# A change to a kernel

A Trainium2 kernel in raw Bass. Each change is traced through the code before it is run; then its result is given, and at the end why.

## The inputs

From the reference program:

~~~python
kernel_name = 'mk_adaln_d2_jaxref_r8_57b593'
~~~

The reference program's inputs, by name, type and shape:

~~~text
L0_attn_hidden_states: float32 [4, 256, 256]
L0_attn_W_qkvz: float32 [256, 12288]
L0_attn_W_ba: float32 [256, 64]
L0_attn_conv_w: float32 [8192, 4]
L0_attn_dt_bias: float32 [32]
L0_attn_A_log: float32 [32]
L0_attn_norm_weight: float32 [128]
L0_attn_W_out: float32 [4096, 256]
L0_ffn_wq_gate: int32 [704, 256]
L0_ffn_s_gate: float32 [704]
L0_ffn_wq_up: int32 [704, 256]
L0_ffn_s_up: float32 [704]
L0_ffn_wq_down: int32 [256, 704]
L0_ffn_s_down: float32 [256]
L0_c: float32 [4, 256]
L0_wmod: float32 [256, 1536]
L1_attn_wq: float32 [256, 256]
L1_attn_wk: float32 [256, 256]
L1_attn_wv: float32 [256, 256]
L1_attn_wo: float32 [256, 256]
L1_ffn_factors: float32 [8, 256, 256]
L1_ffn_bias: float32 [256]
L1_c: float32 [4, 256]
L1_wmod: float32 [256, 1536]
~~~

## The kernel

This version passes the check below. Parts that the changes do not touch are left out, as marked.

~~~python
import concourse.bass as bass
from concourse import mybir
from contextlib import ExitStack
import numpy as np
F32 = mybir.dt.float32
BF16 = mybir.dt.bfloat16
F32R = mybir.dt.float32r
I32 = mybir.dt.int32
ALU = mybir.AluOpType
ACT = mybir.ActivationFunctionType
AX = mybir.AxisListType
B, T, D = 4, 256, 256
P = 128
NC = T // P
NT = B * NC
KC = D // P
NKH, R = 16, 2
NVH = NKH * R
DK = 128
CW = 2 * DK + 2 * R * DK
# ... lines 21 to 26 stand in the diff
HREM = HID - (HT - 1) * P
NH1, HD = 16, 16
RANK = 8
MODS = 6
def build(nc, x_d, wqkvz_d, wba_d, convw_d, dtb_d, alog_d, nw_d, wout_d, wg_d, sg_d, wu_d, su_d, wd_d, sd_d,
# ... lines 32 to 34 left out
    def sem(name):
        if name not in sems:
            sems[name] = outer.enter_context(nc.semaphore(name))
        return sems[name]
    def wait(eng, name, value):
        if isinstance(value, int) and value <= 0:
            return
        eng.wait_ge(sem(name), value)
# ... lines 43 to 49 left out
    with outer:
        def sb(name, shape, dt=F32, ctx=outer):
            return ctx.enter_context(nc.sbuf_tensor(name, shape, dt))
# ... lines 53 to 60 stand in the diff
        hT = sb("hT", [P, KC, B * T])
        eye = sb("eye", [P, T])
# ... lines 63 to 67 left out
        mhalf = sb("mhalf", [P, NT])
# ... lines 69 to 96 left out
        def ln_scalar(act, i, layer, shift, scale):
            for b in range(B):
                act.wait_ge(sem("ln_tr"), i * B + b + 1)
                for k in range(KC):
                    nc.scalar.activation(hT[:, k, b * T:(b + 1) * T], bank[b % 2][:, k * T:(k + 1) * T],
                                         ACT.Identity, bias=modT[:, layer, shift * KC + k, b:b + 1],
                                         scale=modT[:, layer, scale * KC + k, b:b + 1]).then_inc(sem("ln_hT"), 1)
# ... lines 104 to 109 left out
        with ExitStack() as s0:
# ... lines 111 to 165 left out
            def _(dve):
# ... lines 167 to 170 left out
                for l in range(2):
                    dve.wait_ge(sem("mod_tr"), l + 1)
                    half = MODS * KC * B // 2
# ... lines 174 to 198 left out
                src = mrow[:].rearrange("b l (g n) -> b (l g) n", g=2)[:, :, 2 * D:3 * D]
# ... lines 200 to 241 left out
        acc = xn
        with ExitStack() as s1:
            rqk = sb("rqk", [P, KC, 2 * DK], ctx=s1)
            rvz = sb("rvz", [P, KC, 2 * R * DK], ctx=s1)
            wqk = [[sb(f"wqk_{part}{p}", [P, KC, 2 * DK], F32R, ctx=s1) for part in ("hi", "lo")] for p in range(2)]
            wvz = [[sb(f"wvz_{part}{p}", [P, KC, 2 * R * DK], F32R, ctx=s1) for part in ("hi", "lo")] for p in range(2)]
            wo = [sb(f"wo{p}", [P, R, D], ctx=s1) for p in range(2)]
            alb = [sb("alb0", [P, R, B * T], ctx=s1)[:], x[:].rearrange("p t d -> p (t d)").rearrange("p (r n) -> p r n", r=R)]
# ... lines 250 to 268 stand in the diff
            Dm = sb("Dm", [SLOTS, BLK, BLK], ctx=s1)
# ... lines 270 to 292 stand in the diff
            LEAD_QK, LEAD_GRAM, LEAD_VZ = 2 * B, 2 * B - 1, 3
            NG = NKH * B
# ... lines 295 to 307 left out
                        wait(nc.tensor, "bp", at(kh, b, 4))
# ... lines 309 to 318 left out
                wait(nc.tensor, "bp", at(kh, b, 4))
# ... lines 320 to 328 left out
                last.then_inc(sem("gram"), 1)
# ... lines 330 to 349 left out
            def pe_vt(kh, p, b):
# ... lines 351 to 353 left out
                for c in range(NC):
                    for h in range(R):
                        n = c * R + h
                        last = nc.tensor.transpose(bVT[:, n * P:(n + 1) * P], sv[b % 2][:, h, c * P:(c + 1) * P], ident)
                last.then_inc(sem("vt"), 1)
# ... lines 359 to 405 stand in the diff
                    o = bO[:, (c * R + h) * P:(c * R + h + 1) * P]
                    last = nc.tensor.matmul(o, block_of(p, b, h, 0, 0, c), Y[:, 0, h, :], start=True, stop=(c == 0))
                    if c == 1:
                        last = nc.tensor.matmul(o, block_of(p, b, h, 0, 1, 1), Y[:, 1, h, :], start=False, stop=True)
                last.then_inc(sem("o"), 1)
            def pe_ot(kh, p, b):
                wait(nc.tensor, "ogn", at(kh, b, 4, 4))
                v = at(kh, b, 2, 8)
                wait(nc.tensor, "vs", min(v, 2 * NG) if isinstance(v, int) else v)
                for h in range(R):
                    for c in range(NC):
                        n = h * NC + c
                        last = nc.tensor.transpose(bOT[:, n * P:(n + 1) * P], ogn[:, c, h, :], ident)
                last.then_inc(sem("ot"), 1)
# ... lines 420 to 427 stand in the diff
                    last = nc.tensor.matmul(bF[:, c * D:(c + 1) * D], OTs[:, h, c, :], wo[p][:, h, :],
# ... lines 429 to 431 left out
            def beside(kh, p, b, n):
                k2, b2 = shift(kh, b, n)
# ... lines 434 to 473 stand in the diff
                wait(nc.scalar, "silu_" + name, at(kh, b, 1))
                for t in range(2):
                    nc.scalar.activation(dst[:, t, :], bk[:, t * T:(t + 1) * T], ACT.Copy,
                                         scale=cw[p][:, first + t, TAPS - 1:TAPS]).then_inc(sem("tap0_" + name), 1)
            def act_silu_qk(kh, p, b):
                wait(nc.scalar, "conv_qk", at(kh, b, 6, 6))
                wait(nc.scalar, "gram", at(kh, b, 1, -1))
# ... lines 481 to 483 left out
                nc.scalar.activation(sqq[b % 2][:], sqk[b % 2][:], ACT.Square).then_inc(sem("square_qk"), 1)
            def act_silu_z(kh, p, b):
                wait(nc.scalar, "z_mm", at(kh, b, 1, 1))
                nc.scalar.activation(zs[:, b].rearrange("p c n -> p (c n)"), bZ[:], ACT.Silu).then_inc(sem("silu_z"), 1)
            def act_silu_v(kh, p, b):
                wait(nc.scalar, "conv_v", at(kh, b, 6, 6))
                wait(nc.scalar, "vt", at(kh, b, 1, -1))
# ... lines 491 to 522 stand in the diff
                nc.scalar.activation(wqk[p][0][:], rqk[:], ACT.Copy).then_inc(sem("wqk_high"), 1)
            def act_split_vz(kh, p):
                wait(nc.scalar, f"vz_in{p}", (kh - p) * 16 + 32)
                wait(nc.scalar, "z_mm", at(kh - 1, 0, 1))
                nc.scalar.activation(wvz[p][0][:], rvz[:], ACT.Copy).then_inc(sem("wvz_high"), 1)
            def act_turn(kh):
                wait(nc.scalar, "t_step", (kh + 1) * NTS)
                wait(nc.scalar, "t_out1", kh * 32)
                nc.scalar.activation(Tt[:], Tn[:].rearrange("s j i -> s i j"), ACT.Copy).then_inc(sem("t_turned"), 1)
            def act_ots(kh, p, b):
                wait(nc.scalar, "ot", at(kh, b, 1, 1))
                wait(nc.scalar, "f", at(kh, b, 1))
                nc.scalar.activation(OTs[:].rearrange("p h c t -> p (h c t)"), bOT[:], ACT.Copy).then_inc(sem("ots"), 1)
            def act_step(kh, p, b):
# ... lines 537 to 562 stand in the diff
                        wait(nc.vector, "tap0_" + name, at(kh, b, 2, 2))
                    else:
                        wait(nc.vector, "conv_" + name, at(kh, b, 6, 2 * (s - 2) + t + 1))
                    nc.vector.scalar_tensor_tensor(dst[:, t, s:T], bk[:, t * T:(t + 1) * T - s],
                                                   cw[p][:, first + t, TAPS - 1 - s:TAPS - s], dst[:, t, s:T],
                                                   ALU.mult, ALU.add).then_inc(sem("conv_" + name), 1)
# ... lines 569 to 582 left out
            def dve_split_vz(kh, p):
                wait(nc.vector, "wvz_high", kh + 1)
                nc.vector.tensor_tensor(wvz[p][1][:], rvz[:], wvz[p][0][:].bitcast(F32), ALU.subtract).then_inc(sem("wvz_split"), 1)
# ... lines 586 to 590 left out
            def dve_bet(kh, p):
                src = beta[:, :, kh * R:kh * R + R] if isinstance(kh, int) else beta[:, :, bass.ds(kh * R, R)]
# ... lines 593 to 606 stand in the diff
                                        ALU.mult).then_inc(sem("cj"), 1)
            def dve_bp(kh, p, b, h, g1=bG1):
# ... lines 609 to 612 left out
                nc.vector.scalar_tensor_tensor(BP[p][:, b, h, :, 0:T], g1[:].rearrange("p (x t) -> p x t", x=2), cj[i][:, 0, h:h + 1],
# ... lines 614 to 642 stand in the diff
                wait(nc.vector, "acc", at(kh, b, 1, 1 - B))
                nc.vector.tensor_tensor(a, a, bF[:], ALU.add).then_inc(sem("acc"), 1)
            def dve_step(kh, p, b):
                qk, gram, vz, last = (beside(kh, p, b, n) for n in (LEAD_QK, LEAD_GRAM, LEAD_VZ, -1))
                def taps_qk(n):
                    if qk:
                        dve_tap(*qk, "qk", bQK, cqk, 0, n)
                def taps_v(n):
                    if vz:
# ... lines 652 to 699 stand in the diff
            def pool_inverse_start(kh):
                wait(nc.gpsimd, "t_out0", kh * 32)
                wait(nc.gpsimd, "t_turned", kh)
                pool_step_done(nc.gpsimd.memset(Tn[:], 0.0), kh * NTS + 1)
# ... lines 704 to 711 stand in the diff
                    pool_step_done(nc.gpsimd.tensor_tensor(t, Dm[:, j, j + 1:BLK].unsqueeze(2).broadcast_to([SLOTS, r, c]),
                                                           Tn[:, j, 0:c].unsqueeze(1).broadcast_to([SLOTS, r, c]), ALU.mult),
                                   kh * NTS + 2 * j + 3)
# ... lines 715 to 727 stand in the diff
                    pool_inverse(kh + 1, *SPLIT[b])
            def sp_load_qk(kh):
                p = kh % 2
                wait(nc.sync, "wqk_split", kh)
                wait(nc.sync, "conv_qk", at(kh - 1, 0, 6))
                wait(nc.sync, "scan", at(kh - 1, 0, 4))
                nc.sync.dma_start(rqk[:], wqkvz_d[:, kh * CW:kh * CW + 2 * DK].rearrange("(k p) n -> p k n", p=P)).then_inc(sem(f"qk_in{p}"), 16)
                nc.sync.dma_start(cw[p][:, 0:2, :], convw_d[0:2 * NKH * P].rearrange("(x g p) s -> p x g s", x=2, p=P)[:, :, kh, :])\
                    .then_inc(sem(f"qk_in{p}"), 16)
                nc.sync.dma_start(alb[p].rearrange("p r t -> p (r t)"),
                                  alpha_dr[kh * R:(kh + 1) * R, :].rearrange("(o r) t -> o (r t)", o=1).broadcast_to([P, R * B * T]))\
                    .then_inc(sem(f"qk_in{p}"), 16)
            def sp_load_vz(kh):
# ... lines 741 to 743 left out
                nc.sync.dma_start(rvz[:], wqkvz_d[:, kh * CW + 2 * DK:(kh + 1) * CW].rearrange("(k p) n -> p k n", p=P)).then_inc(sem(f"vz_in{p}"), 16)
                nc.sync.dma_start(cw[p][:, 2:4, :], convw_d.rearrange("(g p) s -> p g s", p=P)[:, 2 * NKH + kh * R:2 * NKH + (kh + 1) * R, :])\
                    .then_inc(sem(f"vz_in{p}"), 16)
# ... lines 747 to 780 stand in the diff
                sp.dma_start(nw[:], nw_d.rearrange("(p o) -> p o", o=1)).then_inc(sem("nw_in"), 16)
                sp_load_qk(0)
                sp_load_vz(0)
                sp_load_qk(1)
# ... lines 785 to 803 stand in the diff
            @block.tensor
            def _(pe):
                pe.wait_ge(sem("const1"), 1)
                for g in range(LEAD_QK):
# ... lines 808 to 814 left out
                    if 0 <= g - B < LEAD_VZ:
# ... lines 816 to 818 left out
                            pe_z(0, 0, b, c)
# ... lines 820 to 829 stand in the diff
                    pe_f(NKH - 1, 1, B - 1, c)
            @block.scalar
            def _(act):
# ... lines 833 to 846 left out
                        act_silu_v(0, 0, b)
# ... lines 848 to 857 stand in the diff
                act_ots(NKH - 1, 1, B - 1)
            @block.vector
# ... lines 860 to 865 stand in the diff
                    kh, b = divmod(g, B)
# ... lines 867 to 880 left out
                    if 0 <= g - B < LEAD_VZ:
                        for n in range(1, TAPS):
                            dve_tap(0, 0, b, "v", bV, cv, 2, n)
# ... lines 884 to 922 stand in the diff
            g = gates[:, layer, m, b, :].unsqueeze(1).broadcast_to([P, NC, D])
# ... lines 924 to 1048 left out
        with ExitStack() as s3:
# ... lines 1050 to 1097 left out
            def _(dve):
# ... lines 1099 to 1102 left out
                for n in range(2 * 2 * KC):
                    th, i, m = n // 4, n // 2 % 2, n % 2
                    src, cols = bank[4 + n % 4][:], slice(th * 512, (th + 1) * 512)
# ... lines 1106 to 1348 left out
~~~

## The check

Each version is built for the chip and then run in the instruction-level simulator with its race detector on. The run must end, and the outputs must be finite and agree with the reference within bounds. A version can fail by a data race, a semaphore race, a deadlock, NaN or inf, wrong values, a read of memory that it has not written, or a refusal by the build. The simulator fills memory that was never written with NaN and refuses most reads of bytes that still belong to an earlier tile.

## Change 1, to the kernel above

~~~diff
--- before.py
+++ after.py
@@ -21,6 +21,7 @@
 TAPS = 4
 BLK = 32
 NBLK = P // BLK
+HALF = P // 2
 SLOTS = NC * NBLK * B * R
 HID = 704
 HT = (HID + P - 1) // P
@@ -53,8 +54,8 @@
         bank = [outer.enter_context(nc.psum_tensor(f"bank{i}", [P, 512], F32)) for i in range(8)]
         alpha_dr = nc.dram_tensor("alpha_scratch", [NVH, B * T], F32, kind="Internal").ap()
         gates_dr = nc.dram_tensor("gates_scratch", [2 * 2, B, D], F32, kind="Internal").ap()
-        blkin_dr = nc.dram_tensor("blk_in_scratch", [NC, NBLK, B * R, BLK, BLK], F32, kind="Internal").ap()
-        tinv_dr, ttin_dr = (nc.dram_tensor(name, [NBLK, B, NC, R, BLK, BLK], F32, kind="Internal").ap()
+        blkin_dr = nc.dram_tensor("blk_in_scratch", [B, NBLK, NC, R, BLK, BLK], F32, kind="Internal").ap()
+        tinv_dr, ttin_dr = (nc.dram_tensor(name, [B, NBLK, NC, R, BLK, BLK], F32, kind="Internal").ap()
                             for name in ("tinv_scratch", "tinv_t_scratch"))
         x = sb("x", [P, NT, D])
         xn = sb("xn", [P, NT, D])
@@ -250,19 +251,17 @@
             cw = [sb(f"cw{p}", [P, 4, TAPS], ctx=s1) for p in range(2)]
             bet = [sb(f"bet{p}", [P, NT, R], ctx=s1) for p in range(2)]
             nw = sb("nw", [P, 1], ctx=s1)
-            negoff = sb("negoff", [P, P], ctx=s1)
             ones = sb("ones", [P, 1], ctx=s1)
-            npow = sb("npow", [P, 4], ctx=s1)
-            nscale = sb("nscale", [P, 4], ctx=s1)
+            npow = sb("npow", [P, 8], ctx=s1)
             cqk = sb("cqk", [P, 2, T], ctx=s1)
             sqk = [sb(f"sqk{i}", [P, 2, T], ctx=s1) for i in range(2)]
             sqq = [sb(f"sqq{i}", [P, 2, T], ctx=s1) for i in range(2)]
             cv = sb("cv", [P, R, T], ctx=s1)
             sv = [sb(f"sv{i}", [P, R, T], ctx=s1) for i in range(2)]
-            nrm = [sb(f"nrm{i}", [P, 4], ctx=s1) for i in range(2)]
+            pin = [sb(f"pin{i}", [P, 8], ctx=s1) for i in range(2)]
             rcn = [sb(f"rcn{i}", [P, 2], ctx=s1) for i in range(2)]
             cj = [sb(f"cj{i}", [P, NC, R], ctx=s1) for i in range(2)]
-            vsc = [sb(f"vsc{p}", [P, B, 4], ctx=s1) for p in range(2)]
+            vsc = [sb(f"vsc{p}", [P, B, 8], ctx=s1) for p in range(2)]
             E1 = sb("E1", [P, R, T], ctx=s1)
             E2 = sb("E2", [P, R, P], ctx=s1)
             BP = [sb(f"BP{p}", [P, B, R, 2, T + P], ctx=s1) for p in range(2)]
@@ -270,23 +269,20 @@
             Tn = sb("Tn", [SLOTS, BLK, BLK], ctx=s1)
             Tt = sb("Tt", [SLOTS, BLK, BLK], ctx=s1)
             tmp = sb("tmp", [SLOTS, 256], ctx=s1)
-            T32 = sb("T32", [P, B, NC * R, P], ctx=s1)
-            W32 = sb("W32", [P, B, NC * R, P], ctx=s1)
+            U = sb("U", [P, B, NC * R, HALF], ctx=s1)
+            UT = sb("UT", [P, B, NC * R, P], ctx=s1)
+            A1 = sb("A1", [P, 2 * NC * R, BLK], ctx=s1)
+            A2 = sb("A2", [P, 2 * NC * R, HALF], ctx=s1)
             zs = hT[:].rearrange("p k n -> p (k n)").rearrange("p (b c n) -> p b c n", b=B, c=NC)
             Vs = sb("Vs", [P, B, NC, R, DK], ctx=s1)
-            MTs = sb("MTs", [P, NC, R, P], ctx=s1)
-            xs = sb("xs", [P, 3, R, DK], ctx=s1)
             R2 = sb("R2", [P, R, DK], ctx=s1)
             Y = sb("Y", [P, NC, R, DK], ctx=s1)
-            og = [sb(f"og{i}", [P, NC, R, DK], ctx=s1) for i in range(2)]
+            og = [sb(f"og{i}", [P, NC, R, DK + 1], ctx=s1) for i in range(2)]
             ogn = sb("ogn", [P, NC, R, DK], ctx=s1)
-            junk = sb("junk", [P, DK], ctx=s1)
-            ss = sb("ss", [P, 4], ctx=s1)
-            sse = sb("sse", [P, 4], ctx=s1)
-            ro = sb("ro", [P, 4], ctx=s1)
+            junk = sb("junk", [P, DK + 1], ctx=s1)
             OTs = sb("OTs", [P, R, NC, P], ctx=s1)
-            bQK, bG2, bV, bZ, bVT, bMT, bX, bO = bank
-            bG1, bOT, bF = bQK, bVT, bMT
+            bQK, bG2, bV, bZ, bVT, bF, bX, bO = bank
+            bG1, bOT, bU = bQK, bVT, bO
             NTS = 2 + 2 * (BLK - 1)
             def at(kh, b, per, k=0):
                 return kh * (B * per) + (b * per + k)
@@ -359,47 +355,61 @@
             def block_of(p, b, h, x, c, i):
                 o = i * P if c == 0 else T
                 return BP[p][:, b, h, x, o:o + P]
-            def pe_mt(kh, p, b):
-                wait(nc.tensor, f"t_in0{b}", (kh + 1) * 64)
-                wait(nc.tensor, "acc", at(kh, b, 1, -1))
-                for c in range(NC):
-                    for h in range(R):
-                        last = nc.tensor.matmul(bMT[:, (c * R + h) * P:(c * R + h + 1) * P], T32[:, b, c * R + h, :],
-                                                block_of(p, b, h, 1, c, c), start=True, stop=True)
-                last.then_inc(sem("mt"), 1)
-            def pe_half(kh, b, n):
+            def pe_merge(kh, p, g, stage):
+                n = 2 * kh + g
+                if stage == 0:
+                    wait(nc.tensor, "u_zero", 1)
+                    for b in (2 * g, 2 * g + 1):
+                        wait(nc.tensor, f"t_in0{b}", (kh + 1) * 48)
+                        wait(nc.tensor, f"t_in1{b}", (kh + 1) * 64)
+                    wait(nc.tensor, "og", at(kh, g, 2))
+                else:
+                    wait(nc.tensor, "u_evac", n * 6 + (1, 4, 5)[stage - 1])
+                for i in range(2):
+                    b = 2 * g + i
+                    for m in range(NC * R):
+                        c, h = divmod(m, R)
+                        s = i * NC * R + m
+                        low = BP[p][:, b, h, 1, (T if c else 0):(T if c else 0) + P]
+                        o32, o64 = slice(s * BLK, (s + 1) * BLK), slice(s * HALF, (s + 1) * HALF)
+                        l1 = slice(256 + s * BLK, 256 + (s + 1) * BLK)
+                        if stage == 0:
+                            nc.tensor.matmul(bU[32:64, o32], low[0:32, 32:64], U[0:32, b, m, 0:32], start=True, stop=True)
+                            last = nc.tensor.matmul(bU[96:128, o32], low[64:96, 96:128], U[64:96, b, m, 0:32], start=True, stop=True)
+                        elif stage == 1:
+                            nc.tensor.matmul(bU[0:32, l1], A1[32:64, s, :], UT[32:64, b, m, 32:64], start=True, stop=True)
+                            nc.tensor.matmul(bU[64:96, l1], A1[96:128, s, :], UT[96:128, b, m, 96:128], start=True, stop=True)
+                            last = nc.tensor.matmul(bU[32:64, l1], UT[32:64, b, m, 32:64], A1[32:64, s, :], start=True, stop=True)
+                        elif stage == 2:
+                            last = nc.tensor.matmul(bU[64:128, o64], low[0:64, 64:128], U[0:64, b, m, :], start=True, stop=True)
+                        else:
+                            last = nc.tensor.matmul(bU[0:64, o64], A2[64:128, s, :], UT[64:128, b, m, 64:128], start=True, stop=True)
+                last.then_inc(sem("u_mm"), 1)
+            def pe_solve(kh, p, b, n):
+                half = bX[:, n % 2 * 256:n % 2 * 256 + 256]
                 if n == 0:
                     wait(nc.tensor, "y", at(kh, b, 2))
-                return bX[:, (n + b) % 2 * 256:(n + b) % 2 * 256 + 256]
-            def reader(kh, b, n):
-                if n in (3, 8):
-                    return "y", at(kh, b, 2, 1 if n == 3 else 2)
-                return "x_add", at(kh, b, 7, n + 1 if n < 3 else n)
-            def pe_product(kh, p, b, n):
-                half = pe_half(kh, b, n)
-                c = 0 if n < 4 else 1
-                if n == 3:
-                    wait(nc.tensor, f"t_in1{b}", (kh + 1) * 64)
-                if n == 0:
-                    wait(nc.tensor, "mt_evac", at(kh, b, 1, 1))
+                    wait(nc.tensor, "u_evac", (2 * kh + b // 2) * 6 + 6)
                     wait(nc.tensor, "vs", at(kh, b, 2, 2))
+                elif n == 1:
+                    wait(nc.tensor, "y", at(kh, b, 2, 1))
                 else:
-                    wait(nc.tensor, *reader(kh, b, n - 1))
+                    wait(nc.tensor, "r2", at(kh, b, 1, 1))
                 for h in range(R):
-                    if n in (3, 8):
-                        lhs, rhs = W32[:, b, c * R + h, :], xs[:, 2, h, :]
-                    elif n == 4:
+                    if n == 0:
+                        lhs, rhs = UT[:, b, h, :], Vs[:, b, 0, h, :]
+                    elif n == 1:
                         lhs, rhs = block_of(p, b, h, 1, 0, 1), Y[:, 0, h, :]
                     else:
-                        r = n if c == 0 else n - 5
-                        lhs = MTs[:, c, h, :]
-                        rhs = xs[:, r - 1, h, :] if r else (Vs[:, b, 0, h, :] if c == 0 else R2[:, h, :])
+                        lhs, rhs = UT[:, b, R + h, :], R2[:, h, :]
                     last = nc.tensor.matmul(half[:, h * P:(h + 1) * P], lhs, rhs, start=True, stop=True)
                 last.then_inc(sem("x_mm"), 1)
             def pe_o(kh, p, b, c):
                 if c == 0:
                     wait(nc.tensor, "y", at(kh, b, 2, 1))
                     wait(nc.tensor, "og", at(kh, b, 2))
+                    if b == 1:
+                        wait(nc.tensor, "u_evac", (2 * kh + 1) * 6 + 6)
                 else:
                     wait(nc.tensor, "y", at(kh, b, 2, 2))
                 for h in range(R):
@@ -420,8 +430,7 @@
             def pe_f(kh, p, b, c):
                 if c == 0:
                     wait(nc.tensor, "ots", at(kh, b, 1, 1))
-                    v = at(kh, b, 1, 2)
-                    wait(nc.tensor, "mt_evac", min(v, NG) if isinstance(v, int) else v)
+                    wait(nc.tensor, "acc", at(kh, b, 1))
                     if b == 0:
                         wait(nc.tensor, "wo_scaled", kh + 1)
                 for h in range(R):
@@ -434,40 +443,60 @@
                 return (k2, (p + (b + n) // B) % 2, b2) if exists(kh, b, n) else None
             def pe_step(kh, p, b):
                 qk, gram, vz, vt, last = (beside(kh, p, b, n) for n in (LEAD_QK, LEAD_GRAM, LEAD_VZ, LEAD_VZ - 1, -1))
-                pe_mt(kh, p, b)
                 if gram:
                     pe_gram0(*gram)
                     pe_gram1(*gram)
-                pe_product(kh, p, b, 0)
+                if b == 1:
+                    pe_merge(kh, p, 1, 0)
+                if b:
+                    pe_solve(kh, p, b, 0)
                 if vt:
                     pe_vt(*vt)
-                pe_product(kh, p, b, 1)
+                if b == 1:
+                    pe_merge(kh, p, 1, 1)
+                if b:
+                    pe_solve(kh, p, b, 1)
                 if vz:
                     pe_v(*vz, 0)
-                pe_product(kh, p, b, 2)
+                if b == 1:
+                    pe_merge(kh, p, 1, 2)
                 if vz:
                     pe_v(*vz, 1)
-                pe_product(kh, p, b, 3)
+                if b == 1:
+                    pe_merge(kh, p, 1, 3)
+                if b == 0:
+                    pe_merge(kh, p, 0, 0)
+                if b:
+                    pe_solve(kh, p, b, 2)
                 if qk:
                     pe_qk(*qk, 0)
-                pe_product(kh, p, b, 4)
+                if b == 0:
+                    pe_merge(kh, p, 0, 1)
+                if last:
+                    pe_ot(*last)
                 if qk:
                     pe_qk(*qk, 1)
-                pe_o(kh, p, b, 0)
-                if last:
-                    pe_ot(*last)
-                pe_product(kh, p, b, 5)
+                if b == 0:
+                    pe_merge(kh, p, 0, 2)
                 if last:
                     pe_f(*last, 0)
-                pe_product(kh, p, b, 6)
+                if b == 0:
+                    pe_merge(kh, p, 0, 3)
+                else:
+                    pe_o(kh, p, b, 0)
                 if last:
                     pe_f(*last, 1)
-                pe_product(kh, p, b, 7)
+                if b == 0:
+                    pe_solve(kh, p, b, 0)
                 if vz:
                     pe_z(*vz, 0)
-                pe_product(kh, p, b, 8)
+                if b == 0:
+                    pe_solve(kh, p, b, 1)
                 if vz:
                     pe_z(*vz, 1)
+                if b == 0:
+                    pe_solve(kh, p, b, 2)
+                    pe_o(kh, p, b, 0)
                 pe_o(kh, p, b, 1)
             def act_tap0(kh, p, b, name, bk, dst, first):
                 wait(nc.scalar, name + "_mm", at(kh, b, 1, 1))
@@ -491,32 +520,48 @@
                 nc.scalar.activation(sv[b % 2][:], cv[:], ACT.Silu).then_inc(sem("silu_v"), 1)
             def act_vs(kh, p, b):
                 wait(nc.scalar, "vt", at(kh, b, 1, 1))
-                wait(nc.scalar, "vsc", at(kh, b, 1, 1))
+                wait(nc.scalar, "pow", at(kh, b, 1, 1))
                 for c in range(NC):
                     nc.scalar.activation(Vs[:, b, c], bVT[:, c * 256:(c + 1) * 256].rearrange("p (h d) -> p h d", h=R), ACT.Copy,
                                          scale=vsc[p][:, b, 2 + c:3 + c]).then_inc(sem("vs"), 1)
             def act_y(kh, p, b, c):
-                n = 3 if c == 0 else 8
-                wait(nc.scalar, "x_mm", at(kh, b, 9, n + 1))
+                n = 0 if c == 0 else 2
+                wait(nc.scalar, "x_mm", at(kh, b, 3, n + 1))
                 if c == 0:
                     wait(nc.scalar, "o", at(kh, b, 2))
-                nc.scalar.activation(Y[:, c], bX[:, (n + b) % 2 * 256:(n + b) % 2 * 256 + 256].rearrange("p (h d) -> p h d", h=R),
+                nc.scalar.activation(Y[:, c], bX[:, n % 2 * 256:n % 2 * 256 + 256].rearrange("p (h d) -> p h d", h=R),
                                      ACT.Copy).then_inc(sem("y"), 1)
+            def act_merge(kh, p, g, stage):
+                bs = slice(2 * g, 2 * g + 2)
+                wait(nc.scalar, "u_mm", (2 * kh + g) * 4 + stage + 1)
+                def level1(r):
+                    return bU[r, 256:512].rearrange("p (b m n) -> p b m n", b=2, m=NC * R)
+                if stage == 0:
+                    nc.scalar.activation(A1[:].rearrange("p s n -> p (s n)"), bU[:, 0:256], ACT.Copy, scale=-1.0).then_inc(sem("u_evac"), 1)
+                elif stage == 1:
+                    nc.scalar.activation(U[32:64, bs, :, 0:32], level1(slice(32, 64)), ACT.Copy).then_inc(sem("u_evac"), 1)
+                    nc.scalar.activation(UT[0:32, bs, :, 32:64], level1(slice(0, 32)), ACT.Copy).then_inc(sem("u_evac"), 1)
+                    nc.scalar.activation(UT[64:96, bs, :, 96:128], level1(slice(64, 96)), ACT.Copy).then_inc(sem("u_evac"), 1)
+                elif stage == 2:
+                    nc.scalar.activation(A2[64:128].rearrange("p s n -> p (s n)"), bU[64:128, :], ACT.Copy, scale=-1.0).then_inc(sem("u_evac"), 1)
+                else:
+                    nc.scalar.activation(UT[0:64, bs, :, 64:128], bU[0:64, :].rearrange("p (b m n) -> p b m n", b=2, m=NC * R),
+                                         ACT.Copy).then_inc(sem("u_evac"), 1)
             def act_ss(kh, p, b):
-                wait(nc.scalar, "ro", at(kh, b, 2, -1))
+                wait(nc.scalar, "pow", at(kh, b, 1, 7))
                 for c in range(NC):
                     wait(nc.scalar, "og", at(kh, b, 2, c + 1))
                     for h in range(R):
                         n = c * R + h
                         wait(nc.scalar, "ss", at(kh, b, 4, n))
-                        nc.scalar.activation(junk[:], og[b % 2][:, c, h, :], ACT.Square, accum_out=ss[:, n:n + 1]).then_inc(sem("ss"), 1)
+                        nc.scalar.activation(junk[:], og[b % 2][:, c, h, :], ACT.Square, accum_out=pin[b % 2][:, 4 + n:5 + n]).then_inc(sem("ss"), 1)
             def act_ogn(kh, p, b):
-                wait(nc.scalar, "ro", at(kh, b, 2, 2))
+                wait(nc.scalar, "pow", at(kh, b, 1, 9))
                 wait(nc.scalar, "ot", at(kh, b, 1))
                 for c in range(NC):
                     for h in range(R):
                         n = c * R + h
-                        nc.scalar.activation(ogn[:, c, h, :], og[b % 2][:, c, h, :], ACT.Copy, scale=ro[:, n:n + 1]).then_inc(sem("ogn"), 1)
+                        nc.scalar.activation(ogn[:, c, h, :], og[b % 2][:, c, h, 0:DK], ACT.Copy, scale=vsc[p][:, b, 4 + n:5 + n]).then_inc(sem("ogn"), 1)
             def act_split_qk(kh, p):
                 wait(nc.scalar, f"qk_in{p}", (kh - p) * 24 + 48)
                 wait(nc.scalar, "qk_mm", at(kh - 1, 0, 1))
@@ -537,26 +582,49 @@
                 qk, vz, vt, last = (beside(kh, p, b, n) for n in (LEAD_QK, LEAD_VZ, LEAD_VZ - 1, -1))
                 if last:
                     act_ss(*last)
+                if b == 1:
+                    act_merge(kh, p, 1, 0)
                 if vt:
                     act_silu_z(*vt)
+                if b:
+                    act_y(kh, p, b, 0)
+                if vt:
                     act_vs(*vt)
+                if b == 1:
+                    act_merge(kh, p, 1, 1)
                 if vz:
                     act_tap0(*vz, "v", bV, cv, 2)
-                act_y(kh, p, b, 0)
+                if b == 1:
+                    act_merge(kh, p, 1, 2)
+                if b == 0:
+                    act_merge(kh, p, 0, 0)
                 if last:
                     act_ogn(*last)
+                if b == 1:
+                    act_merge(kh, p, 1, 3)
+                if b:
+                    act_y(kh, p, b, 1)
+                if b == 0:
+                    act_merge(kh, p, 0, 1)
+                if last:
+                    act_ots(*last)
                 if qk:
                     act_tap0(*qk, "qk", bQK, cqk, 0)
-                if last:
-                    act_ots(*last)
+                if b == 0:
+                    act_merge(kh, p, 0, 2)
                 if b == B - 1 and exists(kh, b, 1):
                     act_turn(kh + 1)
                 if vz:
                     act_silu_v(*vz)
+                if b == 0:
+                    act_merge(kh, p, 0, 3)
                 splits(kh, p, b, act_split_qk, act_split_vz)
-                act_y(kh, p, b, 1)
+                if b == 0:
+                    act_y(kh, p, b, 0)
                 if qk:
                     act_silu_qk(*qk)
+                if b == 0:
+                    act_y(kh, p, b, 1)
             def dve_tap(kh, p, b, name, bk, dst, first, s):
                 for t in range(2):
                     if s == 1:
@@ -593,14 +661,15 @@
                 nc.vector.tensor_copy(bet[p][:], src).then_inc(sem("bet"), 1)
             def dve_wo(kh, p):
                 wait(nc.vector, "wo_in", (kh + 1) * 16)
+                wait(nc.vector, "nw_scaled", 1)
                 nc.vector.tensor_scalar(wo[p][:], wo[p][:], nw[:, 0:1], None, ALU.mult).then_inc(sem("wo_scaled"), 1)
             def dve_scales(kh, p, b):
                 i = b % 2
                 wait(nc.vector, "gram", at(kh, b, 1, 1))
-                wait(nc.vector, "vsc", at(kh, b, 1, -1))
-                nc.vector.scalar_tensor_tensor(nrm[i][:], bG2[:, 256:260], 1e-6, nscale[:], ALU.add, ALU.mult).then_inc(sem("nrm"), 1)
+                wait(nc.vector, "pow", at(kh, b, 1, -1))
+                nc.vector.tensor_scalar(pin[i][:, 0:4], bG2[:, 256:260], 1e-6, None, ALU.add).then_inc(sem("nrm"), 1)
                 wait(nc.vector, "nrm", at(kh, b, 1, 1))
-                nc.vector.reciprocal(rcn[i][:], nrm[i][:, 2:4]).then_inc(sem("rcn"), 1)
+                nc.vector.reciprocal(rcn[i][:], pin[i][:, 2:4]).then_inc(sem("rcn"), 1)
                 wait(nc.vector, "rcn", at(kh, b, 1, 1))
                 wait(nc.vector, "bet", kh + 1)
                 nc.vector.tensor_tensor(cj[i][:], bet[p][:, NC * b:NC * (b + 1), :], rcn[i][:].unsqueeze(2).broadcast_to([P, NC, R]),
@@ -614,29 +683,17 @@
                                                E1[:, h, :].unsqueeze(1).broadcast_to([P, 2, T]), ALU.mult, ALU.mult).then_inc(sem("bp"), 1)
                 nc.vector.scalar_tensor_tensor(BP[p][:, b, h, :, T:T + P], bG2[:, 0:2 * P].rearrange("p (x t) -> p x t", x=2), cj[i][:, 1, h:h + 1],
                                                E2[:, h, :].unsqueeze(1).broadcast_to([P, 2, P]), ALU.mult, ALU.mult).then_inc(sem("bp"), 1)
-            def dve_mt(kh, p, b):
-                wait(nc.vector, "mt", at(kh, b, 1, 1))
-                nc.vector.tensor_tensor(MTs[:].rearrange("p c h t -> p (c h) t"), bMT[:].rearrange("p (n t) -> p n t", t=P),
-                                        negoff[:].unsqueeze(1).broadcast_to([P, NC * R, P]), ALU.mult).then_inc(sem("mt_evac"), 1)
-            def dve_x(kh, p, b, n):
-                wait(nc.vector, "x_mm", at(kh, b, 9, n + 1))
-                half = bX[:, (n + b) % 2 * 256:(n + b) % 2 * 256 + 256].rearrange("p (h d) -> p h d", h=R)
-                if n == 4:
-                    wait(nc.vector, "x_add", at(kh, b, 7, 3))
-                    nc.vector.tensor_tensor(R2[:], Vs[:, b, 1], half, ALU.subtract).then_inc(sem("x_add"), 1)
-                else:
-                    rhs = Vs[:, b, 0] if n < 4 else R2[:]
-                    if n == 5:
-                        wait(nc.vector, "x_add", at(kh, b, 7, 4))
-                    nc.vector.tensor_tensor(xs[:, n if n < 4 else n - 5], rhs, half, ALU.add).then_inc(sem("x_add"), 1)
+            def dve_r2(kh, p, b):
+                wait(nc.vector, "x_mm", at(kh, b, 3, 2))
+                nc.vector.tensor_tensor(R2[:], Vs[:, b, 1], bX[:, 256:512].rearrange("p (h d) -> p h d", h=R), ALU.subtract).then_inc(sem("r2"), 1)
             def dve_og(kh, p, b):
                 for c in range(NC):
                     wait(nc.vector, "o", at(kh, b, 2, 2))
                     wait(nc.vector, "silu_z", at(kh, b, 1, 1))
                     if c == 0:
                         wait(nc.vector, "ogn", at(kh, b, 4, -4))
-                    nc.vector.scalar_tensor_tensor(og[b % 2][:, c].rearrange("p h d -> p (h d)"), bO[:, c * 256:(c + 1) * 256],
-                                                   vsc[p][:, b, c:c + 1], zs[:, b, c, :], ALU.mult, ALU.mult).then_inc(sem("og"), 1)
+                    nc.vector.scalar_tensor_tensor(og[b % 2][:, c, :, 0:DK], bO[:, c * 256:(c + 1) * 256].rearrange("p (h d) -> p h d", h=R),
+                                                   vsc[p][:, b, c:c + 1], zs[:, b, c, :].rearrange("p (h d) -> p h d", h=R), ALU.mult, ALU.mult).then_inc(sem("og"), 1)
             def dve_acc(kh, p, b):
                 wait(nc.vector, "f", at(kh, b, 1, 1))
                 a = acc[:, NC * b:NC * (b + 1), :].rearrange("p c d -> p (c d)")
@@ -652,48 +709,40 @@
                         dve_tap(*vz, "v", bV, cv, 2, n)
                 if last:
                     dve_og(*last)
-                dve_mt(kh, p, b)
                 if b == 0:
                     dve_wo(kh, p)
                 if gram and gram[2] == 0:
                     dve_bet(gram[0], gram[1])
-                dve_x(kh, p, b, 0)
                 if gram:
                     dve_scales(*gram)
-                dve_x(kh, p, b, 1)
-                if gram:
                     dve_bp(*gram, 0)
-                dve_x(kh, p, b, 2)
+                if b:
+                    dve_r2(kh, p, b)
                 if gram:
                     dve_bp(*gram, 1)
-                taps_v(1)
-                dve_x(kh, p, b, 4)
-                taps_v(2)
-                taps_qk(1)
-                dve_x(kh, p, b, 5)
-                taps_v(3)
-                dve_x(kh, p, b, 6)
-                taps_qk(2)
-                dve_x(kh, p, b, 7)
-                taps_qk(3)
+                for n in range(1, TAPS):
+                    taps_v(n)
+                for n in range(1, TAPS):
+                    taps_qk(n)
                 if last:
                     dve_acc(*last)
+                if b == 0:
+                    dve_r2(kh, p, b)
                 if qk:
                     for n in range(2 * R):
                         dve_scan(*qk, n)
                 splits(kh, p, b, dve_split_qk, dve_split_vz)
-            def pool_vsc(kh, p, b):
-                wait(nc.gpsimd, "nrm", at(kh, b, 1, 1))
-                wait(nc.gpsimd, "og", at(kh - 2, b, 2, 2))
-                nc.gpsimd.tensor_tensor(vsc[p][:, b, :], nrm[b % 2][:], npow[:], ALU.pow).then_inc(sem("vsc"), 1)
-            def pool_ro(kh, p, b):
-                wait(nc.gpsimd, "ss", at(kh, b, 4, 4))
-                wait(nc.gpsimd, "ro", at(kh, b, 2))
-                nc.gpsimd.tensor_scalar(sse[:], ss[:], 1.0 / DK, 1e-6, ALU.mult, ALU.add).then_inc(sem("ro"), 1)
-                wait(nc.gpsimd, "ro", at(kh, b, 2, 1))
-                wait(nc.gpsimd, "ogn", at(kh, b, 4))
-                nc.gpsimd.tensor_tensor(ro[:], sse[:], mhalf[:, 0:4], ALU.pow).then_inc(sem("ro"), 1)
-            SPLIT = {0: (0, 3), 1: (3, 16), 2: (16, 25), 3: (25, BLK - 1)}
+            def pool_pow(gram, last):
+                lo, hi = (0 if gram else 4), (8 if last else 4)
+                if gram:
+                    kh, p, b = gram
+                    wait(nc.gpsimd, "nrm", at(kh, b, 1, 1))
+                if last:
+                    kh, p, b = last
+                    wait(nc.gpsimd, "ss", at(kh, b, 4, 4))
+                    wait(nc.gpsimd, "og", at(kh, b, 2, 2))
+                nc.gpsimd.tensor_tensor(vsc[p][:, b, lo:hi], pin[b % 2][:, lo:hi], npow[:, lo:hi], ALU.pow).then_inc(sem("pow"), 1)
+            SPLIT = {0: (0, 0), 1: (0, 14), 2: (14, 24), 3: (24, BLK - 1)}
             def pool_step_done(ins, value):
                 ins.then_inc(sem("t_step"), 1)
                 wait(nc.gpsimd, "t_step", value)
@@ -704,8 +753,8 @@
                 pool_step_done(nc.gpsimd.affine_select(out=Tn[:], in_=Tn[:], compare_op=ALU.not_equal, fill=1.0, base=0,
                                                        pattern=[[1, BLK], [-1, BLK]], channel_multiplier=0), kh * NTS + 2)
             def pool_inverse(kh, lo, hi):
-                if lo == 0:
-                    wait(nc.gpsimd, "blk_in", (kh + 1) * 16)
+                if lo == 0 and hi > 0:
+                    wait(nc.gpsimd, "blk_in", (kh + 1) * 16 * B)
                 for j in range(lo, hi):
                     r, c = BLK - 1 - j, j + 1
                     t = tmp[:, 0:r * c].rearrange("p (i c) -> p i c", c=c)
@@ -715,13 +764,9 @@
                     pool_step_done(nc.gpsimd.tensor_tensor(Tn[:, j + 1:BLK, 0:c], Tn[:, j + 1:BLK, 0:c], t, ALU.subtract),
                                    kh * NTS + 2 * j + 4)
                     if kh == 0 and j % 8 == 7:
-                        pool_vsc(1, 1, j // 8)
+                        pool_pow((1, 1, j // 8), None)
             def pool_step(kh, p, b):
-                last, gram = beside(kh, p, b, -1), beside(kh, p, b, LEAD_GRAM)
-                if last:
-                    pool_ro(*last)
-                if gram:
-                    pool_vsc(*gram)
+                pool_pow(beside(kh, p, b, LEAD_GRAM), beside(kh, p, b, -1))
                 if kh + 1 < NKH:
                     if b == 0:
                         pool_inverse_start(kh + 1)
@@ -747,34 +792,42 @@
             def sp_load_wo(kh):
                 wait(nc.sync, "f", at(kh - 1, 0, 1))
                 nc.sync.dma_start(wo[kh % 2][:], wout_d[kh * R * DK:(kh + 1) * R * DK, :].rearrange("(h p) n -> p h n", p=DK)).then_inc(sem("wo_in"), 16)
-            def sp_blocks_in(kh):
-                wait(nc.sync, "bp", at(kh, B - 1, 4, 4))
+            PER_B = SLOTS // B
+            def sp_blocks_in(kh, b):
+                wait(nc.sync, "bp", at(kh, b, 4, 4))
+                wait(nc.sync, "blk_in", kh * 16 * B)
                 for n in range(NBLK):
                     r = slice(n * BLK, (n + 1) * BLK)
                     for c in range(NC):
                         i = (T if c else 0) + n * BLK
-                        nc.sync.dma_start(blkin_dr[c, n].rearrange("u j i -> j u i"),
-                                          BP[kh % 2][r, :, :, 1, i:i + BLK].rearrange("j b h i -> j (b h) i")).then_inc(sem("blk_dr"), 16)
-                wait(nc.sync, "blk_dr", (kh + 1) * 16 * NC * NBLK)
-                nc.sync.dma_start(Dm[:].rearrange("s j i -> s (j i)"), blkin_dr.rearrange("c n u j i -> (c n u) (j i)")).then_inc(sem("blk_in"), 16)
+                        nc.sync.dma_start(blkin_dr[b, n, c].rearrange("h j i -> j h i"),
+                                          BP[kh % 2][r, b, :, 1, i:i + BLK]).then_inc(sem(f"blk_dr{b}"), 16)
+            def sp_blocks_turn(kh, b):
+                wait(nc.sync, f"blk_dr{b}", (kh + 1) * 16 * NC * NBLK)
+                wait(nc.sync, "t_step", kh * NTS)
+                nc.sync.dma_start(Dm[b * PER_B:(b + 1) * PER_B].rearrange("s j i -> s (j i)"),
+                                  blkin_dr[b].rearrange("n c h j i -> (n c h) (j i)")).then_inc(sem("blk_in"), 16)
             def sp_blocks_out(kh):
                 wait(nc.sync, "t_step", (kh + 1) * NTS)
                 for i, (dr, src) in enumerate(((tinv_dr, Tn), (ttin_dr, Tt))):
                     if i == 1:
                         wait(nc.sync, "t_turned", kh + 1)
                     for b in range(B):
-                        wait(nc.sync, f"t_in{i}{b}", kh * 64)
-                    for c in range(NC):
-                        half = slice(c * SLOTS // NC, (c + 1) * SLOTS // NC)
-                        nc.sync.dma_start(dr[:, :, c].rearrange("n b h j i -> (n b) h (j i)"), src[half].rearrange("s j i -> s (j i)"))\
-                            .then_inc(sem(f"t_out{i}"), 16)
+                        wait(nc.sync, f"t_in{i}{b}", kh * (48, 64)[i])
+                    for g in range(2):
+                        nc.sync.dma_start(dr[2 * g:2 * g + 2].rearrange("b n c h j i -> (b n c h) (j i)"),
+                                          src[2 * g * PER_B:2 * (g + 1) * PER_B].rearrange("s j i -> s (j i)")).then_inc(sem(f"t_out{i}"), 16)
                 for b in range(B):
                     wait(nc.sync, "y", at(kh - 1, b, 2, 2))
-                    for i, (dst, dr) in enumerate(((T32, tinv_dr), (W32, ttin_dr))):
-                        wait(nc.sync, f"t_out{i}", (kh + 1) * 32)
-                        for n in range(NBLK):
-                            r = slice(n * BLK, (n + 1) * BLK)
-                            nc.sync.dma_start(dst[r, b, :, r], dr[n, b].rearrange("c h j i -> j (c h) i")).then_inc(sem(f"t_in{i}{b}"), 16)
+                    wait(nc.sync, "t_out0", (kh + 1) * 32)
+                    for n in range(NBLK - 1):
+                        r = slice(n * BLK, (n + 1) * BLK)
+                        nc.sync.dma_start(U[r, b, :, n % 2 * BLK:(n % 2 + 1) * BLK], tinv_dr[b, n].rearrange("c h j i -> j (c h) i"))\
+                            .then_inc(sem(f"t_in0{b}"), 16)
+                    wait(nc.sync, "t_out1", (kh + 1) * 32)
+                    for n in range(NBLK):
+                        r = slice(n * BLK, (n + 1) * BLK)
+                        nc.sync.dma_start(UT[r, b, :, r], ttin_dr[b, n].rearrange("c h j i -> j (c h) i")).then_inc(sem(f"t_in1{b}"), 16)
             block = s1.enter_context(nc.Block())
             @block.sync
             def _(sp):
@@ -785,19 +838,31 @@
                 sp_load_vz(1)
                 sp_load_wo(0)
                 sp.wait_ge(sem("zero"), 2)
-                for kh in range(-1, NKH - 1):
-                    sp_blocks_in(kh + 1)
+                for b in range(B):
+                    sp_blocks_in(0, b)
+                for b in range(B):
+                    sp_blocks_turn(0, b)
+                sp_load_qk(2)
+                for b in range(B - 1):
+                    sp_blocks_in(1, b)
+                sp_blocks_out(0)
+                for kh in range(NKH - 1):
+                    for b in range(B - 1):
+                        sp_blocks_turn(kh + 1, b)
+                    sp_blocks_in(kh + 1, B - 1)
+                    sp_blocks_turn(kh + 1, B - 1)
                     if kh + 3 < NKH:
                         sp_load_qk(kh + 3)
-                    if 0 <= kh and kh + 2 < NKH:
+                    if kh + 2 < NKH:
                         sp_load_vz(kh + 2)
-                    if 0 <= kh:
-                        sp_load_wo(kh + 1)
+                    sp_load_wo(kh + 1)
+                    if kh + 2 < NKH:
+                        for b in range(B - 1):
+                            sp_blocks_in(kh + 2, b)
                     sp_blocks_out(kh + 1)
                 sp.wait_ge(sem("scan"), 4 * NG)
                 for b in range(B):
                     sp.dma_start(x[:, NC * b:NC * (b + 1), :], x_d[b].rearrange("(c p) d -> p c d", p=P)).then_inc(sem("x_in"), 16)
-            LOOP = (1, NKH - 4)
             def steps(one, kh, p):
                 for b in range(B):
                     one(kh, p, b)
@@ -820,10 +885,7 @@
                         if b:
                             pe_vt(0, 0, b - 1)
                 steps(pe_step, 0, 0)
-                with pe.Fori(*LOOP, 2) as kh:
-                    steps(pe_step, kh, 1)
-                    steps(pe_step, kh + 1, 0)
-                for kh in range(NKH - 3, NKH):
+                for kh in range(1, NKH):
                     steps(pe_step, kh, kh % 2)
                 pe_ot(NKH - 1, 1, B - 1)
                 for c in range(NC):
@@ -848,10 +910,7 @@
                 act_split_qk(2, 0)
                 act_turn(0)
                 steps(act_step, 0, 0)
-                with act.Fori(*LOOP, 2) as kh:
-                    steps(act_step, kh, 1)
-                    steps(act_step, kh + 1, 0)
-                for kh in range(NKH - 3, NKH):
+                for kh in range(1, NKH):
                     steps(act_step, kh, kh % 2)
                 act_ss(NKH - 1, 1, B - 1)
                 act_ogn(NKH - 1, 1, B - 1)
@@ -860,6 +919,8 @@
             def _(dve):
                 dve.wait_ge(sem("const1"), 1)
                 dve.wait_ge(sem("nw_in"), 16)
+                nc.vector.tensor_scalar(nw[:], nw[:], float(DK) ** 0.5, None, ALU.mult).then_inc(sem("nw_scaled"), 1)
+                nc.vector.memset(bU[:], 0.0).then_inc(sem("u_zero"), 1)
                 dve_split_qk(0, 0)
                 dve_split_vz(0, 0)
                 for g in range(LEAD_QK):
@@ -884,39 +945,31 @@
                 dve_split_qk(2, 0)
                 dve.wait_ge(sem("acc0"), 1)
                 steps(dve_step, 0, 0)
-                with dve.Fori(*LOOP, 2) as kh:
-                    steps(dve_step, kh, 1)
-                    steps(dve_step, kh + 1, 0)
-                for kh in range(NKH - 3, NKH):
+                for kh in range(1, NKH):
                     steps(dve_step, kh, kh % 2)
                 dve_og(NKH - 1, 1, B - 1)
                 dve_acc(NKH - 1, 1, B - 1)
             @block.gpsimd
             def _(pool):
                 n = 0
-                for t, v in ((negoff[:], -1.0), (ones[:], 1.0), (npow[:, 0:2], -0.5), (npow[:, 2:4], 0.5),
-                             (nscale[:, 0:2], float(DK)), (nscale[:, 2:4], 1.0)):
+                for t, v in ((ones[:], 1.0), (npow[:, 0:2], -0.5), (npow[:, 2:4], 0.5), (npow[:, 4:8], -0.5),
+                             (og[0][:, :, :, DK:DK + 1], (DK * DK * 1e-6) ** 0.5), (og[1][:, :, :, DK:DK + 1], (DK * DK * 1e-6) ** 0.5)):
                     nc.gpsimd.memset(t, v).then_inc(sem("const1a"), 1)
-                    n += 1
-                pool.wait_ge(sem("const1a"), n)
-                for m in range(NBLK):
-                    r = slice(m * BLK, (m + 1) * BLK)
-                    nc.gpsimd.memset(negoff[r, r], 0.0).then_inc(sem("const1a"), 1)
                     n += 1
                 pool.wait_ge(sem("const1a"), n)
                 nc.gpsimd.memset(tmp[:], 0.0).then_inc(sem("const1"), 1)
                 pool.wait_ge(sem("const1"), 1)
-                for t in (T32, W32):
+                for t in (U, UT):
                     nc.gpsimd.memset(t[:].rearrange("p b u t -> p (b u t)"), 0.0).then_inc(sem("zero"), 1)
                 nc.gpsimd.memset(acc[:].rearrange("p t d -> p (t d)"), 0.0).then_inc(sem("acc0"), 1)
                 for b in range(B):
-                    pool_vsc(0, 0, b)
+                    pool_pow((0, 0, b), None)
                 pool_inverse_start(0)
                 pool_inverse(0, 0, BLK - 1)
                 for kh in range(NKH):
                     for b in range(B):
                         pool_step(kh, kh % 2, b)
-                pool_ro(NKH - 1, 1, B - 1)
+                pool_pow(None, (NKH - 1, 1, B - 1))
         mid.close()
         gates = sb("gates", [P, 2, 2, B, D])
         def residual(ch, t_out, b, branch, layer, m, mark):
~~~

### Trace

1. The hunks, in order.
 - `HALF = 64`.
 - `blkin_dr`, `tinv_dr` and `ttin_dr` become b-major.
 - `negoff`, `nscale`, `T32`, `W32`, `MTs`, `xs`, `ss`, `sse` and `ro` go. `U`, `UT`, `A1`, `A2` and `pin` come. `npow` and `vsc` grow to 8 columns, `og` and `junk` to DK+1.
 - Bank 5 becomes `bF`, and `bU` shares bank 7 with `bO`.
 - PE: `pe_merge` and a 3-product `pe_solve` replace `pe_mt` and 9 products. Semaphores are `u_mm`, `u_evac`, `u_zero`, `r2`.
 - ACT: `act_merge`, and new waits in `act_ss` and `act_ogn`.
 - DVE: `dve_r2`, `pin`, `nw_scaled`.
 - Pool: `pool_pow`, new SPLIT.
 - SP: per-b `blk_dr{b}`, a split blocks_in/turn, a new order. The Fori loops are unrolled.

2. Space. T32+W32 were 16384 B per partition, MTs 2048, xs 3072, negoff 512. New are U 4096, UT 8192, A1 1024, A2 2048. The total shrinks.

3. Does `pool_pow(gram, last)` write the wrong slot, since `last` overwrites kh, p, b? At step g, gram is g+7 and last is g-1. They are 8 = 2B apart, so p, b and `pin[b % 2]` agree. With `last` None at g=0, gram (1,3) is used alone on columns 0:4. The names coincide exactly.

4. `pow` counts. The prologue gives 4, then j=7,15,23 give 3, and step g makes g+8. `act_vs(g)` wants g+1, as supplied. `act_ogn(g-1)` wants g+8, which is step g. The final call makes 72 = 63+9. `act_ss(i)` wants i+7, the pow that read `pin` for i-2. `dve_scales(i)` wants i-1, also the read for i-2.

5. Overwriting `vsc[p][:, b, 0:4]` for kh+2: its readers are act_vs and dve_og of kh. `wait "og" at(kh,b,2,2)` on last covers og, and og follows o, y, x_mm and `vs`. Ordered.

6. Scaling. Dropping DK makes og larger by sqrt(DK), so the sum is DK*ss + DK²·1e-6 with the constant column, and its -0.5 power is ro/DK. The product is short by sqrt(DK), which `nw_scaled` restores; `dve_wo` waits for it. The column is set by Pool before `const1`, and `dve_og` writes only 0:DK.

7. Merge algebra. `low[j,i]` is L transposed and U is T.
 - Stage 0 gives L21·T11 on rows 32:64 and 96:128, negated into A1.
 - Stage 1: A1ᵀ·T22ᵀ is T21ᵀ, to `UT[0:32, 32:64]` and `UT[64:96, 96:128]`. T22·A1 goes to `U[32:64, 0:32]`.
 - Stage 2 reads `U[0:64, :]`. Blocks n=0 and n=1 lie at columns 0:32 and 32:64, T21 comes from stage 1, and the upper right is zero by memset.
 - Stage 3 fills `UT[0:64, 64:128]`.
 The signs are right. n=2 sits at `U[64:96, 0:32]`, which stage 0 reads, so 3 DMAs = 48 matches the wait.

8. Is anything unwritten read? ACT stage 0 copies `bU[:, 0:256]`, with quadrants 0 and 2 not written by stage 0. `nc.vector.memset(bU[:], 0.0)` with `u_zero` covers the first trip, and later trips find old o values. Those A1 rows are never operands.

9. Row tiles in one bank. The Trainium skill's PSUM page says writes from different row tiles of one tiling mode into one bank × quadrant collide. Stage 0: row 0 to quadrant 1, row 64 to quadrant 3. Stage 1: row 32 to quadrants 0 and 1, row 96 to quadrant 2. No quadrant has two row tiles, and stages are separated by `u_evac`. The TensorE page lists starts 0/32/64/96, so 96 is legal.

10. `u_evac` adds 1+3+1+1 = 6 per merge, and waits are n*6+1, +4, +5, +6. For kh=0: 1, 4, 5, 6, then 7, 10, 11, 12. For kh=15, g=1: 187, 190, 191, 192. `u_mm` is 4 per merge.

11. Bank 7 sharing. Merge 0 waits og ≥ 8kh, merge 1 waits 8kh+2, so o results are read. `pe_o(b=0)` follows its solve, which waited for merge 0. `pe_o(b=1)` waits (2kh+1)*6+6. Both directions close.

12. bX. n=0 and n=2 use the low half, n=1 the high one. n=1 waits y+1, n=2 waits `r2`, the next n=0 waits both y. x_mm is 3 per b, as ACT expects.

13. Deadlock at b=0. PE: merge00, qk0, merge01, ot, qk1, merge02, f0, merge03, f1, solve0, z0, solve1. ACT: tap0 v, merge00, ogn, merge01, ots, tap0 qk, merge02, silu_v, merge03, splits, y0. Each ACT wait on PE names earlier PE work: ots needs ot, which needs ogn, before it on ACT. Could splits want this step's z, which PE issues behind y0? `act_split_vz(kh')` wants z_mm ≥ 4(kh'-1); for kh'=kh+1 that is an earlier step, for kh+2 it includes z of this step. The schedule in `splits` is left out, so that is not decided here.

14. Deadlock at b=1. ACT: merge10, y0, vs, merge11, tap0 v, merge12, ogn, merge13, y1. PE: merge10, solve0, vt, merge11, solve1, v0, merge12, v1, merge13, solve2. `r2` follows bp 0 on DVE. No cycle.

15. Is zs protected now that `pe_o` at b=0 moved behind `pe_z`? merge(0,0) waits the same og count, and `act_ss` waits og before silu_z. Closed twice.

16. SP order. blocks_in(1,0..2) needs bp 28, from the seven prologue grams; the last needs pow ≥ 5, produced inside inverse(0) once blk_in reaches 64, already issued. In iteration kh, turn(kh+1,3) needs bp of index 4kh+7 from step b=0, and Pool wants it at b=1. blocks_in(kh+2,2) needs bp of step 4kh+3, which needs no t_in of kh+1. For blocks_in(kh+1,3) the blk_in threshold was already passed by the same queue before turn(kh+1) DMAs began, so their increments cannot meet it early.

17. Reuse. `blkin_dr[b]` waits blk_in, Dm waits t_step, tinv/ttin wait kh*48 and kh*64, and U/UT wait y of kh-1, behind all merges of the group. t_out is 2 DMAs = 32. Removed `acc` wait of pe_mt: `pe_f` now carries it on bank 5.

18. Weighing. No fault was found. The riskiest access is merge in the bank of `bO`, closed by the `og` and `u_evac` waits. What remains open is the unseen `splits` schedule and the builder's view of partition 96. A pass is expected.

Verdict before the run: it passes the check (chance of passing: 77 in 100).

### Result

The version passed the check. It also gave the right result on a Trainium2 chip.

## Why change 1 passed

A near version read memory that it had not written, or went out of bounds:

~~~text
RuntimeError: Attempt to read data for psum tensor bank7 (id: 8) accessed memory that's partially uninitialized
~~~

From that version to this one:

~~~diff
--- before.py
+++ after.py
@@ -359,4 +359,5 @@
                 n = 2 * kh + g
                 if stage == 0:
+                    wait(nc.tensor, "u_zero", 1)
                     for b in (2 * g, 2 * g + 1):
                         wait(nc.tensor, f"t_in0{b}", (kh + 1) * 48)
@@ -863,5 +864,4 @@
                 for b in range(B):
                     sp.dma_start(x[:, NC * b:NC * (b + 1), :], x_d[b].rearrange("(c p) d -> p c d", p=P)).then_inc(sem("x_in"), 16)
-            LOOP = (1, NKH - 4)
             def steps(one, kh, p):
                 for b in range(B):
@@ -886,8 +886,5 @@
                             pe_vt(0, 0, b - 1)
                 steps(pe_step, 0, 0)
-                with pe.Fori(*LOOP, 2) as kh:
-                    steps(pe_step, kh, 1)
-                    steps(pe_step, kh + 1, 0)
-                for kh in range(NKH - 3, NKH):
+                for kh in range(1, NKH):
                     steps(pe_step, kh, kh % 2)
                 pe_ot(NKH - 1, 1, B - 1)
@@ -914,8 +911,5 @@
                 act_turn(0)
                 steps(act_step, 0, 0)
-                with act.Fori(*LOOP, 2) as kh:
-                    steps(act_step, kh, 1)
-                    steps(act_step, kh + 1, 0)
-                for kh in range(NKH - 3, NKH):
+                for kh in range(1, NKH):
                     steps(act_step, kh, kh % 2)
                 act_ss(NKH - 1, 1, B - 1)
@@ -927,4 +921,5 @@
                 dve.wait_ge(sem("nw_in"), 16)
                 nc.vector.tensor_scalar(nw[:], nw[:], float(DK) ** 0.5, None, ALU.mult).then_inc(sem("nw_scaled"), 1)
+                nc.vector.memset(bU[:], 0.0).then_inc(sem("u_zero"), 1)
                 dve_split_qk(0, 0)
                 dve_split_vz(0, 0)
@@ -951,8 +946,5 @@
                 dve.wait_ge(sem("acc0"), 1)
                 steps(dve_step, 0, 0)
-                with dve.Fori(*LOOP, 2) as kh:
-                    steps(dve_step, kh, 1)
-                    steps(dve_step, kh + 1, 0)
-                for kh in range(NKH - 3, NKH):
+                for kh in range(1, NKH):
                     steps(dve_step, kh, kh % 2)
                 dve_og(NKH - 1, 1, B - 1)
~~~

The riskiest place is the first `pe_merge(0, 0, 0, 0)`. Its matmuls write only `bU[32:64, o32]` and `bU[96:128, o32]`, over columns 0 to 255. `act_merge` stage 0 then copies `bU[:, 0:256]`, all 128 partitions, into `A1`. `bU` is `bO`, bank 7, and `pe_o` has not yet run, so partitions 64 to 95 hold nothing written.

In the passing version `nc.vector.memset(bU[:], 0.0).then_inc(sem("u_zero"), 1)` writes them. `wait(nc.tensor, "u_zero", 1)` puts the memset before the first matmuls, so it can neither share the bank with them nor erase their results. ACT follows through `u_mm`. The extra `A1` rows are never operands: stage 1 reads only `A1[32:64]` and `A1[96:128]`.

The near version lacks both lines, and its message names `bank7` as "partially uninitialized". The message gives no instruction; the stage 0 copy is the likely reader, since the later copies take only quadrants that their own matmuls wrote. The deciding rule, that a version can fail by a read of memory that it has not written, is the check's.

Afterwards bank 7 is kept apart by `wait(nc.tensor, "og", at(kh, g, 2))` and the `u_evac` waits before the first solve and `pe_o`.

The trace in hindsight. The forecast was right. Step 8 decided it: it found the two quadrants not written by stage 0 and the memset with `u_zero`.

Step 13 counts the wait of `act_split_vz` rightly: in `at(kh - 1, 0, 1)` the 1 is `per` and `k` is 0, so it gives 4(kh'-1). For kh+2 that is 4kh+4, the z issued at b=0. Whether `splits` asks for it there rested on the left-out schedule.

The pass settles that the schedule does not deadlock and that the builder accepts partition 96. The correct chip result also speaks for the merge's tile positions in one bank.

To carry over. When a merge moves into a PSUM bank and its matmuls write only some quadrants, compare the partitions of each evacuating copy with those written on the first trip, and look for an initialising write ordered before the matmuls.
